# A change to a kernel

A Trainium2 kernel in Tile for eight cores. Each change is traced through the code before it is run; then its result is given, and at the end why.

## The inputs

From the reference program:

~~~python
kernel_name = 'mk_prb_d1_jaxref_r4_92c536'
~~~

The reference program's inputs, by name, type and shape, before any split over the cores:

~~~text
L0_attn_x: bfloat16 [4, 1024, 256]
L0_attn_W_qkv: bfloat16 [256, 768]
L0_attn_b_qkv: bfloat16 [768]
L0_attn_W_out: bfloat16 [256, 256]
L0_attn_b_out: bfloat16 [256]
L0_ffn_w_gate: bfloat16 [16, 256]
L0_ffn_w1_e: bfloat16 [16, 128, 256]
L0_ffn_w3_e: bfloat16 [16, 128, 256]
L0_ffn_w2_e: bfloat16 [16, 256, 128]
L0_ffn_w1_s: bfloat16 [256, 256]
L0_ffn_w3_s: bfloat16 [256, 256]
L0_ffn_w2_s: bfloat16 [256, 256]
~~~

## The kernel

This version passes the check below. Parts that the changes do not touch are left out, as marked.

~~~python
import contextlib
import numpy as np
import ml_dtypes
import concourse.bass as bass
import concourse.tile as tile
from concourse import mybir
AF = mybir.ActivationFunctionType
OP = mybir.AluOpType
BF = mybir.dt.bfloat16
F32 = mybir.dt.float32
I32 = mybir.dt.int32
AX = mybir.AxisListType
ET = mybir.EngineType
C0 = 54.0
BMAX = 128.0
MMAX = 10.0
# ... lines 17 to 19 left out
def _tables():
# ... lines 21 to 23 left out
    for gg in range(2):
        for j in range(4):
            for r in range(16):
                src = 16 * (4 * gg + j)
# ... lines 28 to 34 left out
    cf = np.zeros((128, 16), np.float32)
# ... lines 36 to 43 left out
    tb = np.zeros((128, 2, 1024), np.float32)
    for p in range(128):
        tb[p, 0] = cos[p % 8]
        tb[p, 1] = sin[p % 8]
    return cb.astype(bf), cf, tb.astype(bf)
def kernel(tc: tile.TileContext, ins: dict, outs: list) -> None:
# ... lines 50 to 61 left out
    with contextlib.ExitStack() as es:
        cp = es.enter_context(tc.sbuf_pool(name="const", bufs=1))
        wk = es.enter_context(tc.sbuf_pool(name="work", bufs=3))
        pp = es.enter_context(tc.psum_pool(name="ps", bufs=2))
        dp = es.enter_context(tc.tile_pool(name="dram", bufs=1, space=bass.MemoryType.DRAM))
        BUFS = {"s": 2, "g": 1, "u": 1, "a0": 1, "a1": 1}
        def ps(shape, dtype, tag, name):
            return pp.tile(shape, dtype, tag=tag, bufs=BUFS[tag], name=name)
        xt = cp.tile([128, 8, 256], BF, name="xt")
        cb = cp.tile([128, NCB], BF, name="cb")
        brow = cp.tile([6, 128], BF, name="brow")
        cf = cp.tile([128, 16], F32, name="cf")
        wn = cp.tile([128, 2, 768], BF, name="wn")
        tb = cp.tile([128, 2, 1024], BF, name="tb")
# ... lines 76 to 82 left out
        xrT = cp.tile([128, 2, 512], BF, name="xrT")
        tq = cp.tile([128, 2, 512], BF, name="tq")
        xo = cp.tile([128, 4, 256], BF, name="xo")
        ones = cp.tile([128, 128], BF, name="ones")
        warm = cp.tile([128, 1], F32, name="warm")
        epst = cp.tile([128, 1], F32, name="epst")
        zb = cp.tile([128, 512], BF, name="zb")
# ... lines 90 to 95 stand in the diff
                eng.dma_start(out=xt[:, 2 * b : 2 * b + 2, :], in_=x2[b * 256 : (b + 1) * 256, :].rearrange("(t p) c -> p t c", p=128))
            nc.gpsimd.dma_start(out=cb[:], in_=cb_d[:, :])
            nc.gpsimd.dma_start(out=brow[:], in_=bqkv[:].rearrange("(o n) -> o n", n=128))
# ... lines 99 to 111 stand in the diff
            nc.gpsimd.dma_start(out=xo[:], in_=x2[bass.ds(own, 512), :].rearrange("(t p) c -> p t c", p=128))
            nc.sync.dma_start_transpose(out=xrT[:], in_=x2[bass.ds(own, 512), :])
            nc.sync.dma_start_transpose(out=wgT[:], in_=wg[:, :])
            nc.sync.dma_start_transpose(out=w1T[:, :, 2048:2304], in_=w1s[:, :])
            nc.sync.dma_start_transpose(out=w3T[:, :, 2048:2304], in_=w3s[:, :])
            nc.sync.dma_start_transpose(out=w2T[:, 16:18, :], in_=w2s[:, :])
            def swap(c0, c1):
                nc.sync.dma_start(out=wx[0:64, :, c0:c1], in_=w1T[64:128, :, c0:c1])
                nc.sync.dma_start(out=wx[64:128, :, c0:c1], in_=w3T[0:64, :, c0:c1])
# ... lines 121 to 130 left out
                    swap(q * 512 - 512, q * 512)
            swap(1536, 2048)
        ident = cb[:, 0:128]
        bm8 = cb[:, 640:648]
        def sel(gg, s):
            return cb[:, 128 + gg * 256 + s * 128 : 256 + gg * 256 + s * 128]
# ... lines 137 to 265 stand in the diff
                for i in range(12):
                    nc.tensor.matmul(pn[:, i, hg * 8 : hg * 8 + 8], lhsT=sq[hg][:, i * 128 : (i + 1) * 128], rhs=bm8, start=True, stop=True)
# ... lines 268 to 305 stand in the diff
            M = wk.tile([128, 4, 128], F32, name="M", bufs=1)
            nc.vector.memset(M[:], 0.0)
            for g in range(4):
                for j in range(4):
                    rs = slice(64 * (j // 2), 64 * (j // 2) + 64)
                    for qt in range(4):
                        sp = ps([128, 2, 512], F32, "s", "sp")
                        for hf in range(2):
                            nc.tensor.matmul(sp[:, hf, :], lhsT=Qz[rs, g, j % 2, qt * 128 : (qt + 1) * 128], rhs=Kf[rs, g, hf * 512 : (hf + 1) * 512], start=True, stop=True)
                        nc.vector.tensor_reduce(out=M[:, qt, 32 * j + 16 : 32 * j + 17], in_=sp[:].rearrange("p a b -> p (a b)"), axis=AX.X, op=OP.max)
                MT = ps([128, 512], F32, "g", "MT")
                for qt in range(4):
                    nc.tensor.transpose(MT[:, qt * 128 : (qt + 1) * 128], M[:, qt, :], idf[:])
                for jj in range(2):
                    nc.vector.scalar_tensor_tensor(out=Qz[:, g, jj, :], in0=MT[:], scalar=cf[:, 2 + jj : 3 + jj], in1=Qz[:, g, jj, :], op0=OP.mult, op1=OP.add)
        cbc = [cp.tile([128, 4, 2, 16, 32], BF, name=f"cbc{c}") for c in range(2)]
        def gate():
            pg = ps([128, 128], F32, "u", "pg")
            for i in range(4):
                for k in range(2):
# ... lines 326 to 340 stand in the diff
            yield
            V.tensor_tensor(out=lg[:], in0=pgs[:, 0:4, :], in1=lg[:], op=OP.subtract)
            yield
            V.tensor_tensor(out=lg[:], in0=lg[:], in1=ro[:].unsqueeze(2).to_broadcast([128, 4, 16]), op=OP.mult)
            yield
            nc.scalar.activation(out=lg[:], in_=lg[:], func=AF.Tanh, scale=0.5)
            sc = cp.tile([128, 4, 4, 4], F32, name="sc")
            scf = sc[:].rearrange("p t g e -> p (t g e)")
            V.tensor_scalar(out=scf, in0=lg[:].rearrange("p t e -> p (t e)"), scalar1=0.5, scalar2=0.5, op0=OP.mult, op1=OP.add)
            yield
# ... lines 351 to 353 left out
            V.tensor_tensor(out=hi[:], in0=s2[:, :, :, 0], in1=s2[:, :, :, 1], op=OP.max)
            yield
            V.tensor_tensor(out=lo[:], in0=s2[:, :, :, 0], in1=s2[:, :, :, 1], op=OP.min)
            yield
            V.tensor_tensor(out=lo[:], in0=hi[:], in1=lo[:], op=OP.add)
            yield
# ... lines 360 to 362 left out
            V.tensor_tensor(out=gt1[:], in0=lo[:, :, 0], in1=lo[:, :, 1], op=OP.max)
            yield
            V.tensor_tensor(out=gsf, in0=hi[:, :, 0], in1=hi[:, :, 1], op=OP.add)
            yield
            V.tensor_tensor(out=gsf, in0=gsf, in1=gt1[:], op=OP.max)
            yield
            rk = cp.tile([128, 4, 4], F32, name="rk")
            cmp_ = cp.tile([128, 4, 4], F32, name="cmp_")
            V.memset(rk[:], 0.0)
            yield
            for a in range(4):
                ga = gs[:, :, a : a + 1]
                if a > 0:
                    V.tensor_tensor(out=cmp_[:, :, 0:a], in0=ga.to_broadcast([128, 4, a]), in1=gs[:, :, 0:a], op=OP.is_gt)
# ... lines 377 to 396 left out
            for i in range(4):
                V.max(out=m8[:, i, :], in_=mk[:, i, :])
                yield
            V.memset(m8[:, :, 4:8], 0.0)
            yield
            for i in range(4):
                V.match_replace(out=rep[:, i, :], in_to_replace=m8[:, i, :], in_values=mk[:, i, :], imm_value=-2.0)
                yield
            cw = cp.tile([128, 4, 16], F32, name="cw")
            V.scalar_tensor_tensor(out=cw[:], in0=rep[:], scalar=-2.0, in1=sc[:].rearrange("p t g e -> p t (g e)"), op0=OP.is_equal, op1=OP.mult)
            yield
            cw4 = cw[:].rearrange("p t (g e) -> p t g e", e=4)
            V.tensor_tensor(out=cw4, in0=cw4, in1=al[:].unsqueeze(3).to_broadcast([128, 4, 4, 4]), op=OP.mult)
            yield
            ws = cp.tile([128, 4], F32, name="ws")
            V.tensor_reduce(out=ws[:], in_=cw[:], axis=AX.X, op=OP.add)
            yield
            V.tensor_scalar(out=ws[:], in0=ws[:], scalar1=1e-6, scalar2=2.0, op0=OP.add, op1=OP.mult)
            yield
            V.reciprocal(out=ws[:], in_=ws[:])
            yield
            cwb = cp.tile([128, 4, 16], BF, name="cwb")
            V.tensor_tensor(out=cwb[:], in0=cw[:], in1=ws[:].unsqueeze(2).to_broadcast([128, 4, 16]), op=OP.mult)
            yield
            cT = cp.tile([128, 2, 32], BF, name="cT")
            V.transpose(out=cT[:].rearrange("p c k -> p (c k)"), in_=cwb[:].rearrange("p t e -> p (t e)"))
            yield
            cd = dp.tile([2, 128, 32], BF, name="cd")
            G.dma_start(out=cd[:].rearrange("c r k -> r c k"), in_=cT[:])
            for c in range(2):
                G.dma_start(
                    out=cbc[c][:].rearrange("p a t e k -> p (a t e k)"),
                    in_=cd[c].rearrange("r k -> (r k)").rearrange("(o n) -> o n", o=1).to_broadcast([128, 4096]),
                )
        gate_ops = gate()
        def adv(k):
            for _ in range(k):
# ... lines 434 to 447 stand in the diff
            for k in range(2):
                nc.vector.tensor_scalar(out=bvT[:, k, :], in0=ones[:], scalar1=bcol[:, 4 + k : 5 + k], scalar2=None, op0=OP.mult)
        def residual():
            pbo = ps([128, 256], F32, "u", "pbo")
            for k in range(2):
                nc.tensor.matmul(pbo[:], lhsT=bvT[:, k, :], rhs=wo[:, k, :], start=(k == 0), stop=False)
            nc.tensor.matmul(pbo[:], lhsT=ones[0:1, :], rhs=bor[0:1, :], start=False, stop=True)
            brd = cp.tile([128, 256], F32, name="brd")
            nc.scalar.copy(out=brd[:], in_=pbo[:])
            for i in range(4):
                nc.gpsimd.tensor_tensor(out=xres[:, i, :], in0=xo[:, i, :], in1=brd[:], op=OP.add)
        def gu_mm(gp, up, e, a, ts):
            for kk in range(4):
                for r, dst in ((0, gp), (1, up)):
                    src, w = (xoT, (w1T, w3T)[r]) if kk % 2 == r else (xs, wx)
                    rs = slice(64 * r, 64 * r + 64)
                    nc.tensor.matmul(dst[:, a, :], lhsT=w[rs, kk // 2, e * 128 : (e + 1) * 128], rhs=src[rs, kk // 2, ts], start=(kk == 0), stop=(kk == 3))
        def silu_u(gp, up, out_, shape, comb):
            uc = wk.tile(shape, BF, name="uc")
            if comb is None:
                nc.vector.tensor_scalar(out=uc[:], in0=up[:], scalar1=0.5, scalar2=None, op0=OP.mult)
            else:
                nc.vector.tensor_tensor(
                    out=uc[:].rearrange("p e (a k) -> p a e k", k=32), in0=up[:].rearrange("p e (a k) -> p a e k", k=32), in1=comb, op=OP.mult
                )
            t = wk.tile(shape, BF, name="t")
            nc.scalar.activation(out=t[:], in_=gp[:], func=AF.Tanh, scale=0.5)
            gc = wk.tile(shape, BF, name="gc")
            nc.vector.tensor_tensor(out=gc[:], in0=gp[:], in1=uc[:], op=OP.mult)
            nc.vector.scalar_tensor_tensor(out=out_, in0=t[:], scalar=1.0, in1=gc[:], op0=OP.add, op1=OP.mult)
        fresh = [True, True]
        ytile = [None]
        def y_mm(h, a, ts, e):
            for r in range(2):
                rs = slice(64 * r, 64 * r + 64)
                nc.tensor.matmul(acc[r][:, 0:256], lhsT=h[rs, a, ts], rhs=w2T[rs, e, :], start=fresh[r], stop=True, skip_group_check=True)
                fresh[r] = False
        hsh = [cp.tile([128, 2, 256], BF, name=f"hsh{c}") for c in range(2)]
        class Shared:
            def __init__(self, c):
                self.c = c
            def first(self):
                self.gp = ps([128, 2, 256], F32, "g", "gps")
                self.up = ps([128, 2, 256], F32, "u", "ups")
                gu_mm(self.gp, self.up, 16, 0, slice(self.c * 256, (self.c + 1) * 256))
            def second(self):
                gu_mm(self.gp, self.up, 17, 1, slice(self.c * 256, (self.c + 1) * 256))
# ... lines 495 to 498 left out
        class Group:
            def __init__(self, n):
                self.t, self.q = n // 4, n % 4
                self.ts = slice(self.t * 128, self.t * 128 + 128)
            def first(self):
                self.gp = ps([128, 4, 128], F32, "g", "gp")
                self.up = ps([128, 4, 128], F32, "u", "up")
                for a in range(2):
                    gu_mm(self.gp, self.up, 4 * self.q + a, a, self.ts)
            def second(self):
# ... lines 509 to 515 stand in the diff
                ytile[0] = self.t
                if self.q == 0:
                    for a in range(2):
                        y_mm(hsh[self.t // 2], a, slice((self.t % 2) * 128, (self.t % 2) * 128 + 128), 16 + a)
                for a in range(4):
                    y_mm(self.h, a, slice(0, 128), 4 * self.q + a)
# ... lines 522 to 524 left out
        on = [cp.tile([128, nq, 256], BF, name=f"on{c}") for c, (_, nq) in enumerate(chunks)]
        its = [(c, w, kt) for c, (_, nq) in enumerate(chunks) for w in range(2 * nq) for kt in range(8)]
        ptile = {}
        def scores(n):
            c, w, kt = its[n]
            q0, nq = chunks[c]
            ng = 2 // nq
            s = ps([128, 2, 512], F32, "s", "s")
            for i in range(ng):
                g = w * ng + i
                for r in range(2):
                    rs = slice(64 * r, 64 * r + 64)
                    nc.tensor.matmul(
                        s[:, r, i * 256 : i * 256 + 512 // ng], lhsT=Kf[rs, g, kt * 128 : (kt + 1) * 128],
# ... lines 539 to 546 stand in the diff
            c, w, kt = its[n]
            nq = chunks[c][1]
            p = ptile.pop(n)
            for b in range(8):
                if nq == 2:
                    head, slot = 4 * w + b // 2, b
                else:
                    slot = 4 * (b // 2 % 2) + 2 * (b // 4) + b % 2
                    head = 8 * w + slot
                o = 256 + slot * 17
                for r in range(2):
                    rs = slice(64 * r, 64 * r + 64)
                    nc.tensor.matmul(acc[r][:, o : o + 17], lhsT=p[rs, b * 128 : (b + 1) * 128], rhs=Va[rs, kt, head, :], start=fresh[r], stop=True, skip_group_check=True)
                    fresh[r] = False
            if kt == 7:
                last = n == 63
                pa = wk.tile([128, 392], F32, name="pa", bufs=2)
                lo = 0 if ytile[0] is not None and not last else 256
                nc.vector.tensor_copy(out=pa[:, lo:], in_=acc[0][:, lo:392])
                nc.vector.tensor_tensor(out=pa[:, lo:], in0=acc[1][:, lo:392], in1=pa[:, lo:], op=OP.add)
                po_ = pa[:, 256:392].rearrange("p (j q d) -> p j q d", j=8 // nq, q=nq)
                rl = wk.tile([128, 8 // nq, nq], F32, name="rl")
                nc.vector.reciprocal(out=rl[:], in_=po_[:, :, :, 16])
                wd = 128 // nq
                for q in range(nq):
                    nc.vector.tensor_tensor(
                        out=on[c][:, q, w * wd : (w + 1) * wd].rearrange("p (j d) -> p j d", d=16), in0=po_[:, :, q, 0:16],
                        in1=rl[:, :, q : q + 1].to_broadcast([128, 8 // nq, 16]), op=OP.mult,
                    )
                if ytile[0] is not None and not last:
                    yx = xres[:, ytile[0], :]
                    nc.gpsimd.tensor_tensor(out=yx, in0=pa[:, 0:256], in1=yx, op=OP.add)
                    ytile[0] = None
                fresh[:] = [True, True]
        oTs = [cp.tile([128, 2, nq, 128], BF, name=f"oT{c}") for c, (_, nq) in enumerate(chunks)]
        def out_t(c, ks, tag):
            nq = chunks[c][1]
            pt2 = ps([128, len(ks), nq, 128], BF, tag, "pt2")
            for i, k in enumerate(ks):
                for q in range(nq):
                    nc.tensor.transpose(pt2[:, i, q, :], on[c][:, q, k * 128 : (k + 1) * 128], ident)
            return pt2
        def out_c(c, ks, pt2):
            nc.vector.tensor_copy(out=oTs[c][:, ks[0] : ks[-1] + 1], in_=pt2[:])
        def out_mm(c, ks, po):
            for q in range(chunks[c][1]):
                for k in ks:
                    nc.tensor.matmul(po[:, q, :], lhsT=oTs[c][:, k, q, :], rhs=wo[:, k, :], start=(k == 0), stop=(k == 1))
        def out_add(c, po):
            q0, nq = chunks[c]
            nc.vector.tensor_tensor(out=mine[c][:], in0=po[:], in1=xres[:, q0 : q0 + nq, :], op=OP.add)
        def out_a(c):
            out_c(c, (0, 1), out_t(c, (0, 1), "u"))
        def out_b(c):
            po = ps([128, chunks[c][1], 256], F32, "u", "po")
            out_mm(c, (0, 1), po)
            out_add(c, po)
            send(c)
        def send(c):
            q0, nq = chunks[c]
            with tc.collective(replica_groups=[list(range(8))], shared_outs=[every[c][:]], sems=1) as cc:
                (recv,) = cc.sems
                inc = cc.remote_dma_broadcast_einops(every[c][:], mine[c][:].rearrange("p q f -> p (q f)"), remote_sem=recv, repeat="R p f -> S p R f")
                cc.wait_inc(recv, inc, acquire=[every[c][:]])
# ... lines 611 to 638 stand in the diff
            at.setdefault(start[m], []).append((gr.second, 1))
            at.setdefault(start[m], []).append((gr.act, 2))
            if ready[m] is not None:
                at.setdefault(ready[m], []).append((gr.third, 1))
# ... lines 643 to 680 stand in the diff
~~~

## The check

Each version is built for the chip and then run in the instruction-level simulator with its race detector on. The run must end, and the outputs must be finite and agree with the reference within bounds. A version can fail by a data race, a semaphore race, a deadlock, NaN or inf, wrong values, a read of memory that it has not written, or a refusal by the build. The simulator fills memory that was never written with NaN and refuses most reads of bytes that still belong to an earlier tile. Tile gives a tile its slot at its first write; tiles of one tag take their slots in the order in which the code first writes them, while other ready work may be reordered; a deadlock over slots is found when the kernel is built.

## Change 1, to the kernel above

~~~diff
--- before.py
+++ after.py
@@ -90,6 +90,23 @@
         w1f = w1e[:, :, :].rearrange("e f h -> (e f) h")
         w3f = w3e[:, :, :].rearrange("e f h -> (e f) h")
         w2f = w2e[:, :, :].rearrange("e h f -> (e h) f")
+        mv = cp.tile([128, 8, 2], F32, name="mv")
+        rstd = cp.tile([128, 8], F32, name="rstd")
+        nmr = cp.tile([128, 8], F32, name="nmr")
+        xn = cp.tile([128, 8, 256], BF, name="xn")
+        mhalf = cp.tile([128, 4], F32, name="mhalf")
+        def root(b):
+            sl = slice(4 * b, 4 * b + 4)
+            nc.vector.tensor_scalar(out=rstd[:, sl], in0=mv[:, sl, 1], scalar1=1e-5, scalar2=None, op0=OP.add)
+            nc.gpsimd.tensor_tensor(out=rstd[:, sl], in0=rstd[:, sl], in1=mhalf[:], op=OP.pow)
+        def norm(b, tiles):
+            sl = slice(4 * b, 4 * b + 4)
+            nc.vector.scalar_tensor_tensor(out=nmr[:, sl], in0=mv[:, sl, 0], scalar=-1.0, in1=rstd[:, sl], op0=OP.mult, op1=OP.mult)
+            for i in tiles:
+                nc.vector.tensor_scalar(
+                    out=xn[:, i, :], in0=xt[:, i, :], scalar1=rstd[:, i : i + 1], scalar2=nmr[:, i : i + 1],
+                    op0=OP.mult, op1=OP.add,
+                )
         with tc.manual_schedule(engines={ET.SP, ET.Activation, ET.Pool, ET.DVE}):
             for b in range(4):
                 eng = (nc.sync, nc.scalar)[b % 2]
@@ -99,13 +116,24 @@
             nc.scalar.dma_start(out=cf[:], in_=cf_d[:, :])
             nc.scalar.dma_start(out=wn[:], in_=wqkv[:, :].rearrange("(k p) n -> p k n", p=128))
             nc.scalar.dma_start(out=tb[:], in_=tb_d[:, :, :])
-            nc.vector.memset(epst[:], 1e-5)
+            nc.vector.memset(epst[:], 0.0)
+            nc.vector.memset(mhalf[:], -0.5)
             nc.vector.memset(zb[:], 0.0)
             nc.vector.memset(ones[:], 1.0)
-            nc.scalar.activation(out=warm[:], in_=epst[:], func=AF.Sqrt)
+            nc.scalar.activation(out=warm[:], in_=epst[:], func=AF.Tanh)
             pid = nc.partition_id()
             half = pid % 2
             own = half * 512
+            st = cp.tile([128, 8, 6], F32, name="st")
+            for i in range(8):
+                nc.vector.bn_stats(out=st[:, i, :], in_=xt[:, i, :])
+                if i > 0:
+                    nc.vector.bn_aggr(out=mv[:, i - 1, :], in_=st[:, i - 1, :])
+                if i == 4:
+                    root(0)
+                    norm(0, range(0, 4))
+            nc.vector.bn_aggr(out=mv[:, 7, :], in_=st[:, 7, :])
+            root(1)
             nc.gpsimd.dma_start(out=tq[:], in_=tb_d[:, :, bass.ds(own, 512)])
             nc.gpsimd.dma_start(out=wo[:], in_=wout[:, :].rearrange("(k p) n -> p k n", p=128))
             nc.gpsimd.dma_start(out=bor[:], in_=bout[:].rearrange("(o n) -> o n", o=1))
@@ -137,129 +165,65 @@
         acc = [ps([128, 512], F32, f"a{r}", f"acc{r}") for r in range(2)]
         for r in range(2):
             nc.tensor.matmul(acc[r][:], lhsT=zb[64 * r : 64 * r + 64, 0:128], rhs=zb[64 * r : 64 * r + 64, :], start=True, stop=True)
-        mv = cp.tile([128, 8, 2], F32, name="mv")
-        rstd = cp.tile([128, 8], F32, name="rstd")
-        nmr = cp.tile([128, 8], F32, name="nmr")
-        xn = cp.tile([128, 8, 256], BF, name="xn")
         xnT = cp.tile([128, 2, 1024], BF, name="xnT")
         bcol = cp.tile([128, 8], F32, name="bcol")
-        with tc.manual_schedule(engines={ET.PE, ET.Activation, ET.DVE}):
-            def warmup(k):
-                for i in range(k):
-                    nc.tensor.matmul(acc[i % 2][:], lhsT=zb[:, 0:128], rhs=zb[:], start=True, stop=True)
-            warmup(28)
-            pb = ps([128, 8], BF, "s", "pb")
-            nc.tensor.transpose(pb[:, 0:6], brow[:], ident[0:6, 0:6])
-            st = cp.tile([128, 8, 6], F32, name="st")
-            def stats(i):
-                nc.vector.bn_stats(out=st[:, i, :], in_=xt[:, i, :])
-            def aggr(i):
-                nc.vector.bn_aggr(out=mv[:, i, :], in_=st[:, i, :])
-            def root(b):
-                sl = slice(4 * b, 4 * b + 4)
-                nc.scalar.activation(out=rstd[:, sl], in_=mv[:, sl, 1], func=AF.Sqrt, bias=epst[:])
-            def norm(b):
-                sl = slice(4 * b, 4 * b + 4)
-                nc.vector.reciprocal(out=rstd[:, sl], in_=rstd[:, sl])
-                nc.vector.scalar_tensor_tensor(out=nmr[:, sl], in0=mv[:, sl, 0], scalar=-1.0, in1=rstd[:, sl], op0=OP.mult, op1=OP.mult)
-                for i in range(4 * b, 4 * b + 4):
-                    nc.vector.tensor_scalar(
-                        out=xn[:, i, :], in0=xt[:, i, :], scalar1=rstd[:, i : i + 1], scalar2=nmr[:, i : i + 1],
-                        op0=OP.mult, op1=OP.add,
-                    )
-            def tpose(b):
-                for k in range(2):
-                    pt = ps([128, 512], BF, "gu"[k], "pt")
-                    for i in range(4):
-                        nc.tensor.transpose(pt[:, i * 128 : (i + 1) * 128], xn[:, 4 * b + i, k * 128 : (k + 1) * 128], ident)
-                    if b == 1 and k == 0:
-                        nc.vector.tensor_copy(out=xnT[:, k, b * 512 : (b + 1) * 512], in_=pt[:])
-                    else:
-                        nc.scalar.copy(out=xnT[:, k, b * 512 : (b + 1) * 512], in_=pt[:])
-            for i in range(6):
-                stats(i)
-                if i > 0:
-                    aggr(i - 1)
-                if i == 4:
-                    root(0)
-            norm(0)
-            tpose(0)
-            warmup(4)
-            for i in range(6, 8):
-                stats(i)
-                aggr(i - 1)
-            aggr(7)
-            root(1)
-            nc.scalar.activation(out=warm[:], in_=rstd[:, 7:8], func=AF.Tanh)
-            norm(1)
-            nc.vector.tensor_copy(out=bcol[:, 0:6], in_=pb[:, 0:6])
-            tpose(1)
         xoT = cp.tile([128, 2, 512], BF, name="xoT")
-        nc.vector.tensor_copy(out=xoT[:], in_=xnT[:, :, bass.ds(own, 512)])
         xs = cp.tile([128, 2, 512], BF, name="xs")
-        nc.gpsimd.dma_start(out=xs[0:64], in_=xoT[64:128])
-        nc.gpsimd.dma_start(out=xs[64:128], in_=xoT[0:64])
+        def warmup(k):
+            for i in range(k):
+                nc.tensor.matmul(acc[i % 2][:], lhsT=zb[:, 0:128], rhs=zb[:], start=True, stop=True)
+        def tpose(b):
+            for k in range(2):
+                pt = ps([128, 512], BF, "gu"[k], "pt")
+                for i in range(4):
+                    nc.tensor.transpose(pt[:, i * 128 : (i + 1) * 128], xn[:, 4 * b + i, k * 128 : (k + 1) * 128], ident)
+                if b == 1 and k == 0:
+                    nc.vector.tensor_copy(out=xnT[:, k, b * 512 : (b + 1) * 512], in_=pt[:])
+                else:
+                    nc.scalar.copy(out=xnT[:, k, b * 512 : (b + 1) * 512], in_=pt[:])
         Qz = cp.tile([128, 4, 2, 512], BF, name="Qz")
         Kf = cp.tile([128, 4, 1024], BF, name="Kf")
         sq = [cp.tile([128, 1536], BF, name=f"sq{h}") for h in range(2)]
-        ksum = cp.tile([128, 4], F32, name="ksum")
+        ksum = cp.tile([128, 4, 2], F32, name="ksum")
         mq = cp.tile([16, 4], F32, name="mq")
-        krs, qrs = {}, {}
-        def prep_a(hg):
-            kqb = wk.tile([128, 1536], BF, name="kqb", bufs=2)
-            kb, qb = kqb[:, 512:1536], kqb[:, 0:512]
-            kr = wk.tile([128, 2, 1024], BF, name="kr", bufs=2)
-            pk = ps([128, 2, 512], F32, "s", "pk")
-            for hf in range(2):
-                for k in range(2):
-                    nc.tensor.matmul(pk[:, hf, :], lhsT=wn[:, k, 256 + hg * 128 : 384 + hg * 128], rhs=xnT[:, k, hf * 512 : (hf + 1) * 512], start=(k == 0), stop=(k == 1))
-            pq = ps([128, 512], F32, "gu"[hg], "pq")
+        kqb = [cp.tile([128, 1536], BF, name=f"kqb{h}") for h in range(2)]
+        kr = [cp.tile([128, 2, 1024], BF, name=f"kr{h}") for h in range(2)]
+        qr = [cp.tile([128, 2, 512], BF, name=f"qr{h}") for h in range(2)]
+        Qf = [cp.tile([128, 512], BF, name=f"Qf{g}") for g in range(4)]
+        def kproj(hg, hf, dst):
             for k in range(2):
-                nc.tensor.matmul(pq[:], lhsT=wn[:, k, hg * 128 : (hg + 1) * 128], rhs=xoT[:, k, :], start=(k == 0), stop=(k == 1))
-            step = 512 if hg == 0 else 1024
-            for c0 in range(0, 1024, step):
-                hs = slice(c0, c0 + step)
-                nc.scalar.activation(out=kb[:, hs], in_=pk[:].rearrange("p a b -> p (a b)")[:, hs], func=AF.Identity, bias=bcol[:, 2 + hg : 3 + hg])
-                nc.vector.tensor_tensor(out=kr[:, :, hs], in0=kb[:, hs].unsqueeze(1).to_broadcast([128, 2, step]), in1=tb[:, :, hs], op=OP.mult)
-            nc.scalar.activation(out=qb, in_=pq[:], func=AF.Identity, bias=bcol[:, hg : hg + 1])
-            adv(hg)
-            qr = wk.tile([128, 2, 512], BF, name="qr", bufs=2)
-            nc.vector.tensor_tensor(out=qr[:], in0=qb.unsqueeze(1).to_broadcast([128, 2, 512]), in1=tq[:], op=OP.mult)
-            krs[hg], qrs[hg] = kr, qr
-            def squares():
-                nc.gpsimd.tensor_tensor(out=sq[hg][:], in0=kqb[:], in1=kqb[:], op=OP.mult)
-            return squares
-        def prep_b(hg):
-            kr, qr = krs[hg], qrs[hg]
-            pks = [ps([128, 2, 512], F32, "s", "pk2") for gg in range(2)]
-            for hf in range(2):
-                hs = slice(hf * 512, (hf + 1) * 512)
-                for s in range(2):
-                    for gg in range(2):
-                        rs = slice(64 * gg, 64 * gg + 64)
-                        nc.tensor.matmul(pks[gg][:, hf, :], lhsT=sel(gg, s)[rs], rhs=kr[rs, s, hs], start=(s == 0), stop=(s == 1))
-            pqs = [ps([128, 512], F32, "gu"[gg], "pq2") for gg in range(2)]
+                nc.tensor.matmul(dst, lhsT=wn[:, k, 256 + hg * 128 : 384 + hg * 128], rhs=xnT[:, k, hf * 512 : (hf + 1) * 512], start=(k == 0), stop=(k == 1))
+        def qproj(hg, dst):
+            for k in range(2):
+                nc.tensor.matmul(dst, lhsT=wn[:, k, hg * 128 : (hg + 1) * 128], rhs=xoT[:, k, :], start=(k == 0), stop=(k == 1))
+        def kbias(hg, hf, src):
+            nc.scalar.activation(out=kqb[hg][:, 512 + hf * 512 : 1024 + hf * 512], in_=src, func=AF.Identity, bias=bcol[:, 2 + hg : 3 + hg])
+        def qbias(hg, cs, src):
+            nc.scalar.activation(out=kqb[hg][:, cs], in_=src[:, cs], func=AF.Identity, bias=bcol[:, hg : hg + 1])
+        def krope(hg, hf):
+            hs = slice(hf * 512, hf * 512 + 512)
+            nc.vector.tensor_tensor(out=kr[hg][:, :, hs], in0=kqb[hg][:, 512 + hf * 512 : 1024 + hf * 512].unsqueeze(1).to_broadcast([128, 2, 512]), in1=tb[:, :, hs], op=OP.mult)
+        def qrope(hg, cs):
+            nc.vector.tensor_tensor(out=qr[hg][:, :, cs], in0=kqb[hg][:, cs].unsqueeze(1).to_broadcast([128, 2, cs.stop - cs.start]), in1=tq[:, :, cs], op=OP.mult)
+        def ksel(hg, hf, dsts):
             for s in range(2):
                 for gg in range(2):
                     rs = slice(64 * gg, 64 * gg + 64)
-                    nc.tensor.matmul(pqs[gg][:], lhsT=sel(gg, s)[rs], rhs=qr[rs, s, :], start=(s == 0), stop=(s == 1))
-            for gg in range(2):
-                g = 2 * hg + gg
-                nc.scalar.activation(out=Kf[:, g, :], in_=pks[gg][:].rearrange("p a b -> p (a b)"), func=AF.Identity, bias=cf[:, 5:6], accum_out=ksum[:, g : g + 1])
-                Qf = wk.tile([128, 512], BF, name="Qf", bufs=2)
-                if gg == 0:
-                    nc.vector.tensor_scalar(out=Qf[:], in0=pqs[gg][:], scalar1=cf[:, 4:5], scalar2=None, op0=OP.add)
-                else:
-                    nc.scalar.activation(out=Qf[:], in_=pqs[gg][:], func=AF.Identity, bias=cf[:, 4:5])
-                if gg == 0:
-                    adv(3)
-                if g == 3:
-                    return lambda jj: mask(g, jj, Qf)
-                for jj in range(2):
-                    mask(g, jj, Qf)
-                    adv(3)
-        def mask(g, jj, Qf):
-            nc.vector.tensor_scalar(out=Qz[:, g, jj, :], in0=Qf[:], scalar1=cf[:, jj : jj + 1], scalar2=None, op0=OP.mult)
+                    nc.tensor.matmul(dsts[gg], lhsT=sel(gg, s)[rs], rhs=kr[hg][rs, s, hf * 512 : hf * 512 + 512], start=(s == 0), stop=(s == 1))
+        def qsel(hg, cs, dsts):
+            for s in range(2):
+                for gg in range(2):
+                    rs = slice(64 * gg, 64 * gg + 64)
+                    nc.tensor.matmul(dsts[gg][:, cs], lhsT=sel(gg, s)[rs], rhs=qr[hg][rs, s, cs], start=(s == 0), stop=(s == 1))
+        def kfin(g, hf, src):
+            nc.scalar.activation(out=Kf[:, g, hf * 512 : hf * 512 + 512], in_=src, func=AF.Identity, bias=cf[:, 5:6], accum_out=ksum[:, g, hf : hf + 1])
+        def qfin(g, cs, src):
+            nc.vector.tensor_scalar(out=Qf[g][:, cs], in0=src[:, cs], scalar1=cf[:, 4:5], scalar2=None, op0=OP.add)
+        def mask(g, cs):
+            for jj in range(2):
+                nc.vector.tensor_scalar(out=Qz[:, g, jj, cs], in0=Qf[g][:, cs], scalar1=cf[:, jj : jj + 1], scalar2=None, op0=OP.mult)
+        def squares(hg):
+            nc.gpsimd.tensor_tensor(out=sq[hg][:], in0=kqb[hg][:], in1=kqb[hg][:], op=OP.mult)
         def guard_a():
             pn = ps([128, 12, 16], F32, "g", "pn")
             for hg in range(2):
@@ -268,38 +232,30 @@
             mx = cp.tile([128, 2, 16], BF, name="mx")
             nc.vector.tensor_reduce(out=mx[:, 0, :], in_=pn[:, 0:4, :].rearrange("p t h -> p h t"), axis=AX.X, op=OP.max)
             nc.vector.tensor_reduce(out=mx[:, 1, :], in_=pn[:, 4:12, :].rearrange("p t h -> p h t"), axis=AX.X, op=OP.max)
-            adv(3)
-            pnt = ps([16, 2, 128], BF, "u", "pnt")
-            for s in range(2):
-                nc.tensor.transpose(pnt[:, s, :], mx[:, s, :], ident)
-            nc.vector.tensor_reduce(out=mq[:, 0:2], in_=pnt[:], axis=AX.X, op=OP.max)
-        def guard_b(last_mask):
             ks2 = cp.tile([128, 4], BF, name="ks2")
             kss = cp.tile([128, 4], F32, name="kss")
-            nc.vector.tensor_scalar(out=kss[:], in0=ksum[:], scalar1=BMAX / MMAX / 1024.0, scalar2=None, op0=OP.mult)
-            adv(1)
+            nc.vector.tensor_tensor(out=kss[:], in0=ksum[:, :, 0], in1=ksum[:, :, 1], op=OP.add)
+            nc.vector.tensor_scalar(out=kss[:], in0=kss[:], scalar1=BMAX / MMAX / 1024.0, scalar2=None, op0=OP.mult)
             nc.vector.tensor_tensor(out=ks2[:], in0=kss[:], in1=kss[:], op=OP.mult)
-            pkb = ps([16, 8], F32, "s", "pkb")
+            return mx, ks2
+        def guard_b(mx, ks2):
+            pnt = ps([16, 512], BF, "u", "pnt")
+            for s in range(2):
+                nc.tensor.transpose(pnt[:, s * 128 : s * 128 + 128], mx[:, s, :], ident)
+            pkb = ps([16, 8], F32, "g", "pkb")
             for g in range(4):
                 nc.tensor.matmul(pkb[:, 0:1], lhsT=cb[:, 648 + g * 16 : 664 + g * 16], rhs=ks2[:, g : g + 1], start=(g == 0), stop=(g == 3))
-            last_mask(0)
+            nc.vector.tensor_reduce(out=mq[:, 0:2], in_=pnt[:, 0:256].rearrange("p (s n) -> p s n", s=2), axis=AX.X, op=OP.max)
             nc.vector.tensor_tensor(out=mq[:, 2:3], in0=mq[:, 1:2], in1=pkb[:, 0:1], op=OP.max)
-            adv(1)
             nc.vector.tensor_tensor(out=mq[:, 3:4], in0=mq[:, 0:1], in1=mq[:, 2:3], op=OP.mult)
-            adv(1)
             fl = cp.tile([16, 1], BF, name="fl")
             nc.vector.tensor_scalar(out=fl[:], in0=mq[:, 3:4], scalar1=(4.0 * BMAX) ** 2, scalar2=None, op0=OP.is_lt)
-            vproj(range(2, 4))
-            pf = ps([1, 8], F32, "s", "pf")
+            return fl
+        fi = cp.tile([1, 1], I32, name="fi")
+        def guard_c(fl):
+            pf = ps([1, 8], F32, "u", "pf")
             nc.tensor.matmul(pf[:, 0:1], lhsT=fl[:], rhs=ones[0:16, 0:1], start=True, stop=True)
-            last_mask(1)
-            fi = cp.tile([1, 1], I32, name="fi")
             nc.vector.tensor_copy(out=fi[:], in_=pf[:, 0:1])
-            return fi
-        def fallback(fi):
-            good = nc.values_load(fi[0:1, 0:1], engines=[ET.PE, ET.DVE], min_val=0, max_val=16)
-            with tc.If(good < 16, preferred_fallthrough_block=False):
-                true_max()
         def true_max():
             idf = wk.tile([128, 128], F32, name="idf", bufs=1)
             nc.vector.tensor_copy(out=idf[:], in_=ident)
@@ -326,15 +282,16 @@
                     nc.tensor.matmul(pg[:, i * 16 : (i + 1) * 16], lhsT=xrT[:, k, i * 128 : (i + 1) * 128], rhs=wgT[:, k, :], start=(k == 0), stop=(k == 1))
             for k in range(2):
                 nc.tensor.matmul(pg[:, 64:80], lhsT=ones[:], rhs=wgT[:, k, :], start=(k == 0), stop=(k == 1))
+            yield
             V, G = nc.vector, nc.gpsimd
+            pgs = cp.tile([128, 5, 16], F32, name="pgs")
+            V.tensor_copy(out=pgs[:], in_=pg[:, 0:80].rearrange("p (t e) -> p t e", e=16))
+            yield
             mo = cp.tile([128, 4, 2], F32, name="mo")
             nc.vector.tensor_copy(out=mo[:], in_=mv[:, bass.ds(half * 4, 4), :])
             yield
             ro = cp.tile([128, 4], F32, name="ro")
             nc.vector.tensor_copy(out=ro[:], in_=rstd[:, bass.ds(half * 4, 4)])
-            yield
-            pgs = cp.tile([128, 5, 16], F32, name="pgs")
-            V.tensor_copy(out=pgs[:], in_=pg[:, 0:80].rearrange("p (t e) -> p t e", e=16))
             yield
             lg = cp.tile([128, 4, 16], F32, name="lg")
             V.tensor_tensor(out=lg[:], in0=pgs[:, 4:5, :].to_broadcast([128, 4, 16]), in1=mo[:, :, 0:1].to_broadcast([128, 4, 16]), op=OP.mult)
@@ -434,14 +391,12 @@
                 next(gate_ops, None)
         Va = cp.tile([128, 8, 16, 17], BF, name="Va")
         nc.gpsimd.memset(Va[:, :, :, 16:17], 1.0)
-        def vproj(tiles):
-            for i in tiles:
-                pv_ = ps([128, 256], F32, "gu"[i % 2], "pv_")
+        def vproj(i, tag):
+            pv_ = ps([128, 2, 256], F32, tag, "pv_")
+            for a in range(2):
                 for k in range(2):
-                    nc.tensor.matmul(pv_[:], lhsT=xnT[:, k, i * 128 : (i + 1) * 128], rhs=wn[:, k, 512:768], start=(k == 0), stop=(k == 1))
-                dst = Va[:, i, :, 0:16]
-                src = pv_[:].rearrange("p (h d) -> p h d", d=16)
-                nc.scalar.copy(out=dst, in_=src)
+                    nc.tensor.matmul(pv_[:, a, :], lhsT=xnT[:, k, (i + a) * 128 : (i + a + 1) * 128], rhs=wn[:, k, 512:768], start=(k == 0), stop=(k == 1))
+            nc.vector.tensor_copy(out=Va[:, i : i + 2, :, 0:16], in_=pv_[:].rearrange("p a (h d) -> p a h d", d=16))
         xres = cp.tile([128, 4, 256], F32, name="xres")
         bvT = cp.tile([128, 2, 128], BF, name="bvT")
         def bvt():
@@ -509,7 +464,7 @@
                 for a in range(2, 4):
                     gu_mm(self.gp, self.up, 4 * self.q + a, a, self.ts)
             def act(self):
-                self.h = wk.tile([128, 4, 128], BF, name="h", bufs=5)
+                self.h = wk.tile([128, 4, 128], BF, name="h", bufs=8)
                 silu_u(self.gp, self.up, self.h[:], [128, 4, 128], cbc[self.t // 2][:, :, self.t % 2, 4 * self.q : 4 * self.q + 4, :])
             def third(self):
                 assert ytile[0] in (None, self.t)
@@ -539,8 +494,8 @@
                         rhs=Qz[rs, g, :, q0 * 128 : (q0 + nq) * 128], start=True, stop=True,
                     )
             return s
-        def exps(n, s):
-            p = wk.tile([128, 1024], BF, name="p", bufs=6)
+        def exps(n, s, p=None):
+            p = wk.tile([128, 1024], BF, name="p", bufs=6) if p is None else p
             nc.scalar.activation(out=p[:], in_=s[:].rearrange("p a b -> p (a b)"), func=AF.Exp, scale=0.25)
             ptile[n] = p
         def pvs(n):
@@ -611,28 +566,48 @@
             ov = out[:, :, :].rearrange("b t f -> (b t) f").rearrange("(r q p) f -> p r q f", r=8, q=4)
             for q in range(nq):
                 nc.sync.dma_start(out=ov[:, :, q0 + q, :], in_=every[c][:, :, q * 256 : (q + 1) * 256])
-        with tc.manual_schedule(engines={ET.PE, ET.DVE}):
-            sq0 = prep_a(0)
-            adv(3)
-            sq0()
-            sq1 = prep_a(1)
+        C0s, C1s, ALL = slice(0, 256), slice(256, 512), slice(0, 512)
+        with tc.manual_schedule(engines={ET.PE, ET.Activation, ET.DVE}):
+            warmup(10)
+            pb = ps([128, 8], BF, "s", "pb")
+            nc.tensor.transpose(pb[:, 0:6], brow[:], ident[0:6, 0:6])
+            tpose(0)
+            warmup(3)
+            pk = ps([128, 2, 512], F32, "s", "pk")
+            kproj(0, 0, pk[:, 0, :])
+            nc.vector.tensor_copy(out=bcol[:, 0:6], in_=pb[:, 0:6])
+            norm(1, range(4, 8))
+            kbias(0, 0, pk[:, 0, :])
+            warmup(2)
+            tpose(1)
+            krope(0, 0)
+            nc.vector.tensor_copy(out=xoT[:], in_=xnT[:, :, bass.ds(own, 512)])
+            kproj(0, 1, pk[:, 1, :])
+            kbias(0, 1, pk[:, 1, :])
+            pq = ps([128, 512], F32, "g", "pq")
+            qproj(0, pq[:])
+            qbias(0, C0s, pq)
+            krope(0, 1)
+            qrope(0, C0s)
+            qbias(0, C1s, pq)
+            nc.gpsimd.dma_start(out=xs[0:64], in_=xoT[64:128])
+            nc.gpsimd.dma_start(out=xs[64:128], in_=xoT[0:64])
+            squares(0)
             adv(2)
-            sq1()
-            bvt()
-            warmup(2)
-            prep_b(0)
-            warmup(2)
-            last_mask = prep_b(1)
-            guard_a()
-            vproj(range(0, 2))
-            fi = guard_b(last_mask)
-            vproj(range(4, 8))
-            residual()
-            adv(100)
-        fallback(fi)
+            pk0 = ps([128, 2, 512], F32, "s", "pk0")
+            for hf in range(2):
+                ksel(0, hf, [pk0[:, hf, :], acc[hf][:]])
+            kfin(0, 0, pk0[:, 0, :])
+            pqs = [ps([128, 512], F32, "gu"[gg], "pqs") for gg in range(2)]
+            qsel(0, C0s, pqs)
+            kfin(0, 1, pk0[:, 1, :])
+            qfin(0, C0s, pqs[0])
+            mask(0, C0s)
+            qrope(0, C1s)
+            qsel(0, C1s, pqs)
         groups = [Shared(0), Shared(1)] + [Group(n) for n in range(16)]
-        start = [1 + int(m * 3.25) + (m >= 13) for m in range(18)]
-        ready = [None, None, 13, 15, 19, 22, 26, 28, 31, 35, 42, 43, 45, 50, 58, 59, 60, 62]
+        start = [10 + int(m * 2.8) for m in range(18)]
+        ready = [None, None, 18, 21, 23, 27, 34, 35, 36, 38, 42, 44, 46, 50, 58, 59, 60, 61]
         at = {}
         for m, gr in enumerate(groups):
             at.setdefault(start[m], []).append((gr.first, 1))
@@ -643,38 +618,117 @@
             if m in (3, 9, 13):
                 f = lambda c={3: 0, 9: 1, 13: 2}[m], gr=gr: nc.gpsimd.tensor_copy(out=every[c][:, 0, 0:4], in_=gr.h[:, 0, 0:4])
                 at[ready[m]].append((f, 1))
-        at.setdefault(43, []).append((lambda: out_a(0), 3))
-        at.setdefault(46, []).append((lambda: out_b(0), 3))
-        at.setdefault(53, []).append((lambda: out_a(1), 3))
-        at.setdefault(59, []).append((lambda: out_b(1), 3))
+        def later(n, f, ph=3):
+            at.setdefault(n, []).append((f, ph))
+        later(42, lambda: out_a(0))
+        later(45, lambda: out_b(0))
+        later(51, lambda: out_a(1))
+        later(59, lambda: out_b(1))
+        def q_rest():
+            qfin(0, C1s, pqs[0])
+            qfin(1, ALL, pqs[1])
+            adv(2)
+            mask(0, C1s)
+            mask(1, ALL)
+            adv(2)
+        def k1_in():
+            for hf in range(2):
+                kfin(1, hf, acc[hf][:])
+        def v_in(i):
+            vproj(i, "g")
+            vproj(i + 2, "u")
+            adv(2)
+        def k_in():
+            for hf in range(2):
+                t = ps([128, 512], F32, "gu"[hf], "pk")
+                kproj(1, hf, t[:])
+                kbias(1, hf, t[:])
+                adv(2)
+                krope(1, hf)
+        def q_in():
+            t = ps([128, 512], F32, "g", "pq")
+            qproj(1, t[:])
+            qbias(1, ALL, t)
+            adv(4)
+            qrope(1, ALL)
+            squares(1)
+        def k_sel(hf):
+            ts = [ps([128, 512], F32, "gu"[gg], "pks") for gg in range(2)]
+            ksel(1, hf, [t[:] for t in ts])
+            for gg in range(2):
+                kfin(2 + gg, hf, ts[gg][:])
+            adv(5)
+        def q_sel():
+            ts = [ps([128, 512], F32, "gu"[gg], "pqs") for gg in range(2)]
+            qsel(1, ALL, ts)
+            for gg in range(2):
+                qfin(2 + gg, ALL, ts[gg])
+                adv(2)
+            for gg in range(2):
+                mask(2 + gg, ALL)
+                adv(2)
+        later(0, k1_in, 1)
+        later(0, lambda: v_in(0))
+        later(1, q_rest, 0)
+        later(1, lambda: v_in(4))
+        later(2, k_in)
+        later(3, q_in)
+        later(4, lambda: k_sel(0))
+        later(5, lambda: k_sel(1))
+        later(6, q_sel)
+        later(7, lambda: (bvt(), residual(), adv(100)))
+        gd = []
+        later(8, lambda: gd.append(guard_a()))
+        later(9, lambda: gd.append(guard_b(*gd[0])))
+        later(9, lambda: guard_c(gd[1]))
+        def step(n, sn):
+            fs = at.get(n, [])
+            end, late = n > 0 and n % 8 == 0, n % 8 == 1
+            if end:
+                if n == 64:
+                    out_c(2, (0,), out_t(2, (0,), "g"))
+                    po2.append(ps([128, 1, 256], F32, "u", "po"))
+                    out_mm(2, (0,), po2[0])
+                pvs(n - 1)
+            if n + 1 < 64 and sn is None:
+                sn = scores(n + 1)
+            for ph in range(4):
+                for f, k in fs:
+                    if k == ph:
+                        f()
+                if ph == 0 and n >= 1 and not late and not end:
+                    pvs(n - 1)
+                if ph == 1 and n + 1 < 64:
+                    exps(n + 1, sn)
+            if late and n >= 1:
+                pvs(n - 1)
+        def fallback(w):
+            keep = dict(ptile)
+            assert sorted(keep) == [w - 2, w - 1]
+            good = nc.values_load(fi[0:1, 0:1], engines=[ET.PE, ET.Activation, ET.DVE], min_val=0, max_val=16)
+            with tc.If(good < 16, preferred_fallthrough_block=False):
+                true_max()
+                fresh[:] = [True, True]
+                for n in range(w):
+                    exps(n, scores(n), keep.get(n))
+                    if n not in keep:
+                        pvs(n)
+            ptile.update(keep)
+        W = 15
+        po2 = []
+        with tc.manual_schedule(engines={ET.PE, ET.Activation, ET.DVE}):
+            exps(0, scores(0))
+            for n in range(W):
+                step(n, None)
+        fallback(W + 1)
         with tc.manual_schedule(engines={ET.PE, ET.Activation}):
-            exps(0, scores(0))
-            for n in range(65):
-                fs = at.get(n, [])
-                end, late = n > 0 and n % 8 == 0, n % 8 == 1
-                if end:
-                    if n == 64:
-                        out_c(2, (0,), out_t(2, (0,), "g"))
-                        po2 = ps([128, 1, 256], F32, "u", "po")
-                        out_mm(2, (0,), po2)
-                    pvs(n - 1)
-                if n + 1 < 64:
-                    sn = scores(n + 1)
-                for ph in range(4):
-                    for f, k in fs:
-                        if k == ph:
-                            f()
-                    if ph == 0 and n >= 1 and not late and not end:
-                        pvs(n - 1)
-                    if ph == 1 and n + 1 < 64:
-                        exps(n + 1, sn)
-                if late and n >= 1:
-                    pvs(n - 1)
+            for n in range(W, 65):
+                step(n, None)
             pt2 = out_t(2, (1,), "g")
             yx = xres[:, 3, :]
             nc.vector.tensor_tensor(out=yx, in0=acc[0][:, 0:256], in1=yx, op=OP.add)
             out_c(2, (1,), pt2)
             nc.vector.tensor_tensor(out=yx, in0=acc[1][:, 0:256], in1=yx, op=OP.add)
-            out_mm(2, (1,), po2)
-            out_add(2, po2)
+            out_mm(2, (1,), po2[0])
+            out_add(2, po2[0])
             send(2)
~~~

### Trace

1. The diff, in order.
 - `mv`, `rstd`, `nmr`, `xn` move up. `mhalf` [128,4] F32 is new. `root` becomes DVE add plus a GpSimd `OP.pow`. `norm(b, tiles)` is DVE only.
 - The load block: `epst` becomes 0, `warm` uses Tanh, and stats, aggregation, both roots and `norm(0, ...)` run there.
 - The old PE/ACT/DVE block goes. `tpose` and `warmup` stay as functions. `prep_a` and `prep_b` split into `kproj`, `qproj`, `kbias`, `qbias`, `krope`, `qrope`, `ksel`, `qsel`, `kfin`, `qfin` and `mask`. `kqb`, `kr`, `qr`, `Qf` become lists of `cp` tiles. `ksum` is [128,4,2].
 - The guard is split into three, and `fi` moves out.
 - In `gate`, a yield follows the matmuls and `pgs` is copied at once.
 - `vproj(i, tag)` takes two row tiles into one [128,2,256] tile, evacuated by DVE.
 - `h` gets 8 bufs. `exps` takes an optional `p`.
 - The main block: a prologue, then steps 0 to 14 under PE/ACT/DVE manual order, then `fallback(16)`, then steps 15 to 64. New jobs are hung on steps 0 to 9 with `later`.

2. Normalisation. DVE writes `mhalf[:]` before `root(0)` reads it. The pow operands are `rstd[:, sl]` and `mhalf[:]`, both [128,4] F32 in SBUF, so the GpSimd ban on PSUM, which the Trainium skill states, is not touched. At `i == 4`, `bn_aggr` of tile 3 has just been issued, so `mv[:, 0:4]` is complete; `root(1)` follows `bn_aggr` of tile 7. Pool's earlier work is DMA issue, which does not wait on DVE. `norm(1, range(4, 8))` comes in the later block, after `root(1)`. These reads have writers under the right names.

3. Warm-up and eps. Does any printed line still need `epst` to be 1e-5? The Sqrt that used it as bias is removed, and 1e-5 is now the immediate in `root`. Only `warm` reads it. Closed.

4. Prologue slots. `BUFS = {"s": 2, "g": 1, "u": 1, ...}`. "s": `pb`, `pk`, then `pk0`, which needs `pb` released by the `bcol` copy; that copy is issued earlier on DVE. "g": `pt` of `tpose(0)`, `pt` of `tpose(1)`, `pq`, `pqs[0]`. `pq` is last read by `qbias(0, C1s, pq)` on ACT, before `qsel`. "u": `pt`, `pt`, `pg` from `adv(2)`, `pqs[1]`. The second gate step is the `pgs` copy, which is the last read of `pg`, and `adv(2)` includes it. So both `pqs` tiles obtain slots.

5. `ksel` for hf 0 and 1 writes group 0 into `pk0[:, hf, :]` and group 1 into `acc[hf]`. These are four different banks. ACT reads `acc[hf]` in `k1_in` at step 0, phase 1, before the first `pvs`, which opens with `start=fresh[r]` true. `y_mm` later meets cleared bits in columns 0 to 255, so it overwrites first. No stale sum there.

6. `pqs` in halves. `qsel(0, C0s, pqs)` writes columns 0:256, and `qsel(0, C1s, pqs)` writes 256:512 with its own start. The second start clears bits, not data, as the Trainium skill's PSUM page says, and the first half's accumulation is already finished. After the prologue, the only read of `pqs` so far is `qfin(0, C0s, pqs[0])`. Nothing has read `pqs[1]`, nor columns 256:512 of `pqs[0]`.

7. Who finishes `pqs`? `q_rest` has `qfin(0, C1s, pqs[0])` and `qfin(1, ALL, pqs[1])`, and it is hung by `later(1, q_rest, 0)`: step 1, phase 0. So the single slots of "g" and "u" stay taken until two DVE instructions of step 1 have run.

8. Step 0 by hand. `end` is false (n = 0). `scores(1)` takes an "s" tile. Phase 0: nothing is hung at step 0, and `n >= 1` fails. Phase 1: `k1_in` on ACT, then `exps(1, sn)`. Phase 3: `v_in(0)` from `later(0, lambda: v_in(0))`, with the default `ph=3`. It runs `vproj(0, "g")`, whose `pv_ = ps([128, 2, 256], F32, tag, "pv_")` has tag "g", bufs 1. Its PE matmuls are the first write and need the slot of `pqs[0]`. Then comes `nc.vector.tensor_copy(out=Va[:, i : i + 2, :, 0:16], in_=pv_...)`. After it `vproj(2, "u")` does the same against `pqs[1]`. The groups' first start is `10 + int(0)` = 10, so nothing else sits at step 0.

9. Can the slot free in time? Suspicion: does anything let `qfin(0, C1s, pqs[0])` run before the `Va` copy? Both are DVE instructions inside `with tc.manual_schedule(engines={ET.PE, ET.Activation, ET.DVE})`, which names DVE, so the order on DVE is the traced order: the `Va` copy of step 0, then `q_rest` of step 1. The chain is then:
 - the PE matmuls of `vproj(0, "g")` wait for the release of `pqs[0]`;
 - that release waits for DVE `qfin(0, C1s, pqs[0])`;
 - this follows the DVE `Va` copy in order;
 - that copy reads `pv_`, so it waits for the same PE matmuls.
 The cycle has one PE node and two DVE nodes. The "u" slot adds a second cycle of the same form with `pqs[1]`. No data value or timing enters it.

10. Could `pv_` take another slot? Tag "g" has `bufs=BUFS[tag]` = 1, and `pqs` is a live tile because `q_rest` still refers to it. Tiles of one tag are first written in code order, so `pv_` cannot be skipped either. The suspicion stands.

11. The remaining jobs, briefly. Steps 1 to 6 each allocate and read their "g"/"u" tiles within the same function: `v_in(4)`, `k_in`, `q_in`, `k_sel`, `q_sel`. `guard_a` and `guard_b` do too. `scores(8)` at step 7 needs `Qz` and `Kf` of group 1, made by `q_rest` and `k1_in`; `scores(16)` at step 15 needs group 2, made at steps 4 to 6. These are ordered.

12. `fallback(16)`. After step 14, `exps` has reached 15 and `pvs` 13, so `keep` is {14, 15}, as the assert demands. Inside the If, 14 new `p` tiles pass through 4 free slots of 6 and are read by `pvs` at once; 14 and 15 are rewritten in place. `fresh` ends false on both paths, after `pvs(13)`. `ytile[0]` is None, since the first `third` is at step 18. Shared groups at 10 and 12 finish with "g" and "u" in their own step, and the next start is 15, so no such tile spans the If.

13. Weighing. Normalisation, the split guard and the replay all close on printed lines. The slot cycle of steps 7 to 10 does not, and it is met on every schedule when slots are assigned at build, before any value is computed. The remaining doubt is whether manual order pins DVE strictly; the block naming DVE indicates it does. The forecast is a deadlock over the "g" slot between `vproj` and the unread `pqs`.

Verdict before the run: it deadlocks (chance of passing: 7 in 100).

### Result

The version deadlocked.

~~~text
concourse.bass_interp.DeadlockException: Deadlock detected!
Tile pv__377 (needed by I-378, InstMatmult from kernel.py::398) is waiting for a slot of tag 'g' of pool 'ps' (bufs=1); all of that tag's slots are held by pqs_347.
If the tiles on a line above must be live at the same time, raise bufs= for their tag or give some of them another tag.
Core 0, ins I-379, InstMatmult from kernel.py::398 deadlocked waiting for instruction I-378, InstMatmult from kernel.py::398 to start in instruction I-379
Core 0, ins I-380, InstMatmult from kernel.py::398 deadlocked waiting for instruction I-379, InstMatmult from kernel.py::398 to start in instruction I-380
Core 0, ins I-382, InstTensorCopy from kernel.py::399 deadlocked waiting for instruction I-379, InstMatmult from kernel.py::398 to complete in instruction I-382
Core 0, ins I-382, InstTensorCopy from kernel.py::399 deadlocked waiting for instruction I-381, InstMatmult from kernel.py::398 to complete in instruction I-382
Core 0, ins I-387, InstMatmult from kernel.py::398 deadlocked waiting for instruction I-385, InstMatmult from concourse/kernel
~~~

## Trying a fix

Steps 7 to 10 found it: `pv__377` of `vproj(0, "g")` cannot take the one "g" slot held by `pqs_347`, whose last read comes from `later(1, q_rest, 0)`, behind DVE copy I-382. `q_rest` must precede `v_in(0)`; that frees "u" too. The message is cut.

~~~diff
--- before.py
+++ after.py
@@ -670,5 +670,5 @@
         later(0, k1_in, 1)
         later(0, lambda: v_in(0))
-        later(1, q_rest, 0)
+        later(0, q_rest, 0)
         later(1, lambda: v_in(4))
         later(2, k_in)
~~~

At step 0, phase 0 now issues both final `qfin` reads before phase 3 issues the `Va` copies, so each `pqs` slot can free before its `pv_` needs it. The inputs of `q_rest` are written in the prologue, and its gate steps only move earlier in the same order. The tile counts do not change, and later "g" and "u" tiles are drained within their own step. The unrun parts, chiefly the replay inside the If and the GpSimd power, could still hide a second fault. Chance of passing: 77 in 100.

The patched version passed the check.

The run confirms that moving `q_rest` cures the deadlock; the patched version was not run on a chip. The "u" half was not tested alone. The change keeps all its jobs; DVE gives up doing the `Va` copies ahead of `q_rest`. Hanging `v_in(0)` on step 1 would also fit, since `pvs(0)` is late there. "drained within their own step" fails for `po2`, read after the loop, and for `Shared` rests on left-out lines.

## Why change 1 failed

The rule is the check's: a tile gets its slot at its first write, and a deadlock over slots is found at build. A slot with one buffer therefore cannot pass to the next tile when a reader of the old tile stands, on an engine held in manual order, behind an instruction that needs the new one. In the kernel before change 1, `prep_b` issued the reads of its `pqs` tiles before `vproj` began.

On a chip. The build stops while the instructions are being ordered, so no program exists and nothing reaches a chip.

The trace in hindsight. Step 9 decided it, and steps 7 and 8 supply its order.

The doubt in step 13, whether manual order pins DVE, is in effect settled: the build stopped with `pqs_347` still holding "g", and the patched version, which only moves `q_rest` earlier, passed. The "u" cycle of step 9 is not named in the printed part of the message and was not run alone.

Step 11's mapping of `scores(8)` and `scores(16)` to groups rests on `chunks`, which is left out. Step 12's claim that the shared groups finish with "g" and "u" in their own step rests on the left-out end of `Shared`.

To carry over. When a change defers the last readers of a tile whose tag has no spare buffer to a later step, list every tile of that tag first written in between, and check whether its first write, its evacuation or any other instruction that waits for it precedes those readers on an engine held in manual order.
